# A change to a kernel

A Trainium2 kernel in raw Bass. Each change is traced through the code before it is run; then its result is given, and at the end why.

## The inputs

From the reference program:

~~~python
kernel_name = 'mk_audio_tower_d2_tok_audfeat2048_r4_8ef179'
~~~

The reference program's inputs, by name, type and shape:

~~~text
x: float32 [128, 96, 512]
L0_attn_wq: float32 [512, 512]
L0_attn_wk: float32 [128, 512]
L0_attn_wv: float32 [128, 512]
L0_attn_wo: float32 [512, 512]
L0_ffn_w1: float32 [1365, 512]
L0_ffn_w3: float32 [1365, 512]
L0_ffn_w2: float32 [512, 1365]
L1_attn_Wq: float32 [512, 512]
L1_attn_Wk: float32 [512, 128]
L1_attn_Wv: float32 [512, 128]
L1_attn_Wo: float32 [512, 512]
L1_ffn_gate_up_packed: int32 [2816, 64]
L1_ffn_gate_up_scales: float16 [4, 2816]
L1_ffn_down_packed: int32 [512, 176]
L1_ffn_down_scales: float16 [11, 512]
~~~

## The kernel

This version passes the check below. Parts that the changes do not touch are left out, as marked.

~~~python
import math
import numpy as np
import concourse.bass as bass
from concourse import mybir
from collections import namedtuple
from contextlib import ExitStack
F32 = mybir.dt.float32
F16 = mybir.dt.float16
BF16 = mybir.dt.bfloat16
I32 = mybir.dt.int32
ALU = mybir.AluOpType
ACT = mybir.ActivationFunctionType
AX = mybir.AxisListType
def run(step, first, last):
    for n in range(first, last + 1):
        step(n // 2, n % 2)
# ... lines 17 to 20 left out
def wait(eng, sem, count):
    if not isinstance(count, int) or count > 0:
        eng.wait_ge(sem, count)
def wait_alone(eng, passed, sem, count):
    if not isinstance(count, int) or count > 0:
        eng.wait_ge(sem, count)
        if not isinstance(count, int):
# ... lines 28 to 38 left out
def inside(t, tiles):
    return not isinstance(t, int) or 0 <= t < tiles
# ... lines 41 to 45 left out
def token_mixer(nc, sb, ps, sem, qk_dram, vt_dram, ident_dram, rden_dram, h_dram, SEQS=128):
    C, T = 32, qk_dram.shape[2]
    P = 128
    B = P // C
    NT = T // P
    TILES = SEQS // B
    SCALE = float(C) ** -0.5
    PARTS = 3
    KS = PARTS * C
    KM = KS + 2
    SLOTS = B * NT
    HALF = SLOTS // 2
    USES = SLOTS + 2
# ... lines 59 to 66 stand in the diff
    qk = [sb(f"tm_qk{i}", [P, 2, B, T], F16) for i in range(2)]
    vt = [sb(f"tm_vt{i}", [P, NT, C, B], F32) for i in range(2)]
    ones = sb("tm_ones", [P, C], F32)
    negmax = [sb(f"tm_negmax{i}", [P, SLOTS], F32) for i in range(2)]
    mrow = [sb(f"tm_mrow{i}", [HALF, 2, P], F16) for i in range(2)]
    prob = [sb(f"tm_prob{i}", [P, NT, T], F32) for i in range(B)]
    nd = [sb(f"tm_nd{i}", [P, 2, T], F32) for i in range(2)]
    dens = [sb(f"tm_dens{i}", [P, E], F32) for i in range(2)]
# ... lines 75 to 89 left out
    s1_read = sem("tm_s1_read")
# ... lines 91 to 95 left out
    added_done = sem("tm_added_done")
    last_added = sem("tm_last_added")
    sums_done = sem("tm_sums_done")
    values_out = sem("tm_values_out")
    sums_out = sem("tm_sums_out")
    dens_in = [sem(f"tm_dens_in{i}") for i in range(2)]
    rden_done = sem("tm_rden_done")
    rden_out = [sem(f"tm_rden_out{i}") for i in range(2)]
# ... lines 104 to 113 stand in the diff
        return 2 * pair + q, half
    def place(m):
        return m if m < 2 else m + 1 if m < 10 else m + 2
    def store_rows(eng, passed, t, u):
        wait_alone(eng, passed, norm_done, t + 1)
        eng.dma_start(h_dram[bass.ds(t * P, P), :], nd[u][:, 0, :]).then_inc(stored[u], 16)
    def turned(pair):
        return 2 if pair else 11
    def use(t, p):
        if isinstance(t, int) and t == 0:
            return p - (p > 2)
        if isinstance(t, int) and t == TILES:
            return USES * t - 1
        return USES * t + p - 1
    def freed(t, p):
        q = BEFORE[p]
        if not isinstance(t, int):
# ... lines 131 to 133 left out
        if q < 0:
            return use(t - 1, q + USES) + 1 if t > 0 else 0
        return use(t, q) + 1
    def sums_bank(t):
        if isinstance(t, int) and t == TILES - 1:
            return s2[:, 0, 0, :]
        return s1[:, SUMS_BANK, :]
    def sync(sp):
        sp.dma_start(ident[:, :], ident_dram).then_inc(ident_in, 16)
        sp.wait_ge(ones_set, 3)
        def stack(t, u, b):
            if inside(t, TILES):
                wait_alone(sp, sp_passed, xlo_done, t + 1)
                wait_alone(sp, sp_passed, s2_ready, 8 * (t - 2) + 4 * (b // 2) + 4)
                c = slice(b * C, (b + 1) * C)
                for g, (lo, hi) in enumerate(((0, 2), (0, 3), (1, 2))):
                    sp.dma_start(qk[u][g * C:(g + 1) * C, :, b, :],
                                 xs[u][c, lo:hi + 1:hi - lo, :]).then_inc(stacked[u][b], 16)
        def maxima(t, u, pair):
            if inside(t, TILES):
                wait_alone(sp, sp_passed, s1_read, use(t + pair, turned(pair)) + 1)
                for part in range(2):
                    sp.dma_start(qk[u][KS + part:KS + part + 1, 0, 2 * pair:2 * pair + 2, :]
                                 .rearrange("o b (i t) -> o (b i) t", i=NT),
                                 mrow[pair][:, part, :]).then_inc(mrow_in[pair], 16)
        def inverses(t, u, half):
            if inside(t, TILES):
                wait_alone(sp, sp_passed, rden_done, t + 1)
                wait_alone(sp, sp_passed, rows_in[u], 16 * half)
                sp.dma_start(rden_dram[u].rearrange("b (a e) -> (b a) e", e=E), rden[u][:, :])\
                    .then_inc(rden_out[u], 16)
        def inverse_rows(t, u, half):
            if inside(t, TILES):
                wait_alone(sp, sp_passed, rden_out[u], 16 * (half + 1))
                wait_alone(sp, sp_passed, norm_done, t - 1)
                sp.dma_start(rows[u][:, :], rden_dram[u].unsqueeze(1).broadcast_to([B, C, T]))\
                    .then_inc(rows_in[u], 16)
        def store(t):
            store_rows(sp, sp_passed, t, t % 2)
# ... lines 173 to 185 stand in the diff
    def all_rows(sp):
        for u in range(2):
            sp.wait_ge(stored[u], 16 * (TILES // 2))
    def gpsimd(pool):
        def x_lo(t, u):
            if inside(t, TILES):
                wait(pool, xhi_done, t + 1)
# ... lines 193 to 198 left out
                    .then_inc(norm_done, 1)
        def add(t, b):
            if inside(t, TILES):
                wait(pool, exp_done, 8 * t + (3, 4, 7)[b])
                wait(pool, sums_done, t)
                pool.tensor_tensor(added[b][:, :, :], prob[b][:, 0:2, :], prob[b][:, 2:4, :], ALU.add)\
                    .then_inc(added_done, 1)
# ... lines 206 to 215 stand in the diff
        def load(t, u):
            if inside(t, TILES):
                wait_alone(act, act_passed, xlo_done, t - 1)
                act.dma_start(xqk[u][:, :, :], qk_dram[bass.ds(t * P, P)]).then_inc(qk_in[u], 16)
        def load_values(t, u):
            if inside(t, TILES):
                wait_alone(act, act_passed, pv_done, 4 * (t - 1))
                act.dma_start(vt[u][:, :, :, :].rearrange("p j c b -> p j (c b)"),
                              vt_dram[bass.ds(t * T, T), :].rearrange("(j p) n -> p j n", p=P)).then_inc(v_in[u], 16)
        def store(t, u):
            if inside(t, LATE):
                store_rows(act, act_passed, t, u)
# ... lines 228 to 245 left out
        def copy_values(t, u, half):
# ... lines 247 to 250 left out
        def copy_sums(t, u):
            if inside(t, TILES):
                wait(act, sums_done, t + 1)
                nc.scalar.copy(nd[u][:, 1, :], sums_bank(t)).then_inc(sums_out, 1)
        def denominators(t, u):
            if inside(t, TILES):
                wait_alone(act, act_passed, sums_out, t + 1)
# ... lines 258 to 278 stand in the diff
            dve.memset(qk[u][KS:KM, 1, :, :], 1.0).then_inc(ones_set, 1)
        dve.memset(ones[:, :], 1.0).then_inc(ones_set, 1)
        def maxes(t, u, m):
            if inside(t, TILES):
                p = place(m)
                wait(dve, s1_ready, use(t, p) + 1)
                nc.vector.tensor_reduce(negmax[u][:, m:m + 1], s1[:, BANK[p], :], AX.X, ALU.max,
                                        negate=True).then_inc(s1_read, 1)
        def maxima_parts(t, pair):
            if inside(t, TILES):
                p = turned(pair)
                turn = s1[0:HALF, BANK[p], 0:P]
                wait(dve, s1_ready, use(t + pair, p) + 1)
# ... lines 292 to 294 left out
                nc.vector.tensor_tensor(mrow[pair][:, 1, :], turn, mrow[pair][:, 0, :],
                                        ALU.subtract).then_inc(s1_read, 1)
        def inverse_sums(t, u, half):
            if inside(t, TILES):
                wait(dve, dens_in[u], 16 * (half + 1))
                wait(dve, rden_out[u], 16 * half)
                nc.vector.reciprocal(rden[u][:, :], dens[u][:, :]).then_inc(rden_done, 1)
        def add_last(t):
            if inside(t, TILES):
                wait(dve, exp_done, 8 * t + 8)
# ... lines 305 to 311 stand in the diff
                pair = MAXIMA_AT.get(g)
# ... lines 313 to 322 stand in the diff
        pe.wait_ge(ones_set, 3)
        def scores_for_max(t, u, half, m):
            if inside(t, TILES):
                b, i = divmod(m, NT)
                if i == 0:
                    wait(pe, stacked[u][b], 48 * (half + 1))
                wait(pe, s1_read, freed(t, place(m)))
                if place(m) == FIRST_BEHIND_SUMS:
                    wait(pe, sums_out, t - 1)
                nc.tensor.matmul(s1[:, BANK[place(m)], :], qk[u][0:KS, 0, b, i * P:(i + 1) * P],
                                 qk[u][0:KS, 1, b, :], start=True, stop=True).then_inc(s1_ready, 1)
        def maxima(t, u, pair):
            if inside(t, TILES):
                p = turned(pair)
                wait(pe, s1_read, freed(t + pair, p))
                nc.tensor.transpose(s1[0:HALF, BANK[p], 0:P], negmax[u][:, HALF * pair:HALF * (pair + 1)],
                                    ident[:, :]).then_inc(s1_ready, 1)
# ... lines 340 to 363 left out
        def sum_probs(t, j):
            if inside(t, TILES):
                if j == 0:
                    wait(pe, added_done, 3 * (t + 1))
                    wait(pe, last_added, t + 1)
                    if isinstance(t, int) and t == TILES - 1:
                        wait(pe, exp_done, 8 * t + 8)
                    elif isinstance(t, int) and t == TILES - 2:
# ... lines 372 to 385 stand in the diff
                pair = MAXIMA_AT.get(g)
                if pair is not None:
# ... lines 388 to 400 stand in the diff
                      PreviousStage(rows_ready, all_rows, (s1_read, USES * TILES), (values_out, TILES), (sums_out, TILES), exps_done))
def attention(nc, sb, ps, sem, pre, h_dram, out_dram, wqkv_dram, wo_dram, const, HKV, D, rope, before, stage, TILES=32):
    P, L, DM = 128, 32, 512
    R = 4
    B = P // L
    KT = DM // P
    G = HKV // 2
# ... lines 408 to 424 left out
    if rope:
# ... lines 426 to 486 left out
    def sync(sp):
        consts = [(ident, "ident"), (ident16, "ident16"), (select, "select"), (bias, pre + "bias"),
                  (own, "own")]
        if rope:
            consts += [(cos, "cos"), (sin, "sin")]
        def prepare(i):
            if i <= KT:
                load_weights(sp, i)
            else:
                for dst, name in consts:
                    sp.dma_start(dst[:], const[name]).then_inc(c_in, 16)
        def load(t, u):
            if inside(t, TILES):
                wait_alone(sp, s["sp_passed"], s["xn_done"], t - 1)
                if isinstance(t, int) and t < FROM + 5:
# ... lines 502 to 507 left out
        def store(t, u):
            if inside(t, TILES):
                wait_alone(sp, s["sp_passed"], s["out_done"], t + 1)
                sp.dma_start(out_dram[bass.ds(t * P, P), :], hout[u][:, :]).then_inc(stored[u], 16)
        def step(k, u, later=None):
            n = 2 * k + u
            load(n + 5, 1 - u)
            if later is not None:
                later(n + 5 - TILES)
            store(n - 2, u)
            load_residual(n, u)
# ... lines 519 to 524 left out
    def gpsimd(pool):
        def prepare(i):
            if i < KT + 1:
                weights_low(pool, i)
            else:
                pool.wait_ge(c_in, 16 * (7 if rope else 5))
                pool.wait_ge(set_up, 8)
# ... lines 532 to 536 left out
        def cross(t, u, part):
            if inside(t, TILES) and rope:
# ... lines 539 to 548 left out
        def rotate(t, part):
            if inside(t, TILES) and rope:
# ... lines 551 to 559 left out
                pool.tensor_tensor(rot[:, cols], turned[:, cols], crossed[:, cols], ALU.add)\
                    .then_inc(s["rot_done"], 1)
        def q_lo(t, u):
            if inside(t, TILES):
                wait_alone(pool, s["pool_passed"], s["qhi_done"], t + 1)
                src = rot if rope else qkv[u]
# ... lines 566 to 582 left out
        def step(k, u, later=None):
            n = 2 * k + u
            inverse_deviation(n + 4, u)
            if later is not None:
                later(n + 3 - TILES)
            cross(n + 2, u, 0)
            rotate(n + 2, 0)
            cross(n + 2, u, 1)
            rotate(n + 2, 1)
            q_lo(n + 2, u)
            values(n + 1, 1 - u)
        return prepare, step
    def scalar(act):
        def prepare(i):
            if i < KT:
                act.wait_ge(w_in[i], 16)
                nc.scalar.copy(wqkv[0][:, i, :], wstage[:, i, :]).then_inc(w_hi, 1)
            elif i == KT:
                act.wait_ge(wo_in, 16)
                nc.scalar.copy(wo[0][:, :, :], wostage[:, :].rearrange("p (r n) -> p r n", r=R)).then_inc(w_hi, 1)
            else:
                act.wait_ge(set_up, 8)
# ... lines 605 to 638 left out
        def copy_q(t, u):
            if inside(t, TILES):
                wait(act, s["q_ready"], t + 1)
                wait(act, s["qlo_done"], t - 1)
                wait(act, s["klo_done"], t - 1)
                wait(act, s["v_done"], 2 * (t - 1))
                nc.scalar.copy(qkv[u][:, 0:DQ], bankB[:, 0:DQ]).then_inc(s["q_copied"], 1)
        def copy_kv(t, u):
            if inside(t, TILES):
                wait(act, s["kv_ready"], t + 1)
                nc.scalar.copy(qkv[u][:, DQ:DALL], bankC[:, 0:2 * DKV]).then_inc(s["kv_copied"], 1)
# ... lines 650 to 662 left out
        def q_hi(t, u):
            if inside(t, TILES):
                if rope:
# ... lines 666 to 669 left out
                src = rot if rope else qkv[u]
                nc.scalar.copy(qs[:, :, :, 0, :], src[:, 0:DQ].rearrange("p (h r d) -> p r h d", h=HKV, r=R))\
                    .then_inc(s["qhi_done"], 1)
        def k_hi(t, u):
            if inside(t, TILES):
                if rope:
                    wait(act, s["rot_done"], 2 * t + 2)
                else:
                    wait(act, s["kv_copied"], t + 1)
                wait(act, s["kT_ready"], t)
                src = rot if rope else qkv[u]
                nc.scalar.copy(kp[:, 0, :, :, :], src[:, DQ:DQ + DKV].rearrange("p (h d) -> p h d", h=HKV)
                               .unsqueeze(2).broadcast_to([P, HKV, 2, D])).then_inc(s["khi_done"], 1)
        def x_normalised(t, u):
            if inside(t, TILES):
                wait(act, s["offset_done"], t + 1)
# ... lines 686 to 702 stand in the diff
            k_hi(n + 2, u)
# ... lines 704 to 710 stand in the diff
                weights_low(dve, i)
            elif i == KT + 1:
                dve.memset(minus_half[:, :], -0.5).then_inc(set_up, 1)
                for i in range(4):
                    dve.memset(kT[:, i // 2, i % 2, :, :, :], 0.0).then_inc(set_up, 1)
                dve.memset(vlo[0][:, :, :, D], 0.0)
                dve.memset(vlo[1][:, :, :, D], 0.0).then_inc(set_up, 1)
            else:
                dve.wait_ge(c_in, 16 * (7 if rope else 5))
                for u in range(2):
                    nc.vector.tensor_copy(vhi[u][:, :, :, D], own[:, :].unsqueeze(1).broadcast_to([P, HKV, B]))\
                        .then_inc(set_up, 1)
# ... lines 723 to 730 left out
        def variance_eps(t, u):
            if inside(t, TILES):
                wait(dve, s["mv_done"], t + 1)
                nc.vector.tensor_scalar(veps[u][:, :], mv[u][:, 1:2], EPS, None, ALU.add)\
# ... lines 735 to 740 left out
        def residual(t, u, half):
            if inside(t, TILES):
# ... lines 743 to 745 left out
                nc.vector.tensor_tensor(hout[u][:, :], bankB[:, :], hres[u][:, :], ALU.add)\
# ... lines 747 to 770 left out
        def turn(t, u, part):
            if inside(t, TILES) and rope:
# ... lines 773 to 780 left out
        def inverse_sums(t):
            if inside(t, TILES):
                wait(dve, s["o_ready"], t + 1)
                nc.vector.reciprocal(rden[:, :, :, :].rearrange("p f g b -> p f (g b)"),
                                     bankO[:, :, 0:G * B * W].rearrange("p f (n w) -> p f n w", w=W)[:, :, :, D])\
                    .then_inc(s["rden_done"], 1)
# ... lines 787 to 802 left out
        def k_lo(t, u):
            if inside(t, TILES):
                src = rot if rope else qkv[u]
# ... lines 806 to 809 left out
        def step(k, u, statistics=None, normalised=None, low=None):
# ... lines 811 to 814 left out
            inverse_sums(n - 1)
# ... lines 816 to 820 left out
            if statistics is not None:
# ... lines 822 to 826 left out
            if normalised is not None:
# ... lines 828 to 830 left out
            if low is not None:
                low(n + 3 - TILES)
        return prepare, step
    def tensor(pe):
        def prepare(i):
            pe.wait_ge(c_in, 16 * (7 if rope else 5))
            pe.wait_ge(set_up, 8)
            pe.wait_ge(w_ready, KT)
            pe.wait_ge(*before.banks_abc_free)
        def transpose_q(t):
            if inside(t, TILES):
                wait(pe, s["qlo_done"], t + 1)
                wait(pe, s["qT_copied"], t)
                if isinstance(t, int) and t == 0:
# ... lines 845 to 863 left out
        def project_out(t):
            if inside(t, TILES):
                if isinstance(t, int) and t == 0:
                    wait(pe, w_ready, KT + 1)
                wait(pe, s["yTlo_done"], t + 1)
                wait(pe, s["q_copied"], t + 4 if not isinstance(t, int) else min(t + 4, TILES))
# ... lines 870 to 876 left out
        def scores(t):
            if inside(t, TILES):
# ... lines 879 to 881 left out
                if isinstance(t, int) and t == 0:
                    wait(pe, *before.bank_s_free)
                cols = NB // 2 // B
                for i in range(SB):
                    span = slice(i * NB // SB, (i + 1) * NB // SB)
                    nc.tensor.matmul(S[:, span], select[:, :], bias[:, span], start=True, stop=False)
                    blocks = [(f, b) for f in range(2) for b in range(B)]
                    mine = blocks[i * len(blocks) // SB:(i + 1) * len(blocks) // SB]
# ... lines 890 to 921 left out
        def weigh_values(t, u):
            if inside(t, TILES):
# ... lines 924 to 926 left out
                if isinstance(t, int) and t == 0:
# ... lines 928 to 934 left out
        def transpose_y(t):
            if inside(t, TILES):
                wait(pe, s["y_done"], t + 1)
                wait(pe, s["xlo_done"], t + 4 if not isinstance(t, int) else min(t + 4, TILES))
# ... lines 939 to 942 left out
        def step(k, u, rows_read=None, transpose=None):
            n = 2 * k + u
            scores(n)
            transpose_q(n + 1)
            weigh_values(n - 1, 1 - u)
            transpose_k(n + 1)
            project(n + 2, u, bankB[:, 0:DQ], slice(0, DQ), "q_ready", "out_done", n - 1)
            if rows_read is not None:
                rows_read(n + 3 - TILES)
            transpose_y(n - 1)
            project(n + 2, u, bankC[:, 0:2 * DKV], slice(DQ, DALL), "kv_ready", "kT_act", n + 2)
            transpose_probs(n)
            transpose_x(n + 3, 1 - u)
            if transpose is not None:
                transpose(n + 3 - TILES)
            project_out(n - 1)
# ... lines 959 to 962 left out
def mixer_into_attention(nc, ctx, mixer, att, ternary, down, beside, beside_scalar, beside_vector, beside_tensor,
                         rows_free):
    block = ctx.enter_context(nc.Block())
    WO = att.weights
    BEGIN, TABLES = WO + 1, WO + 2
    @block.sync
    def _(sp):
        prepare, step = att.sync(sp)
        prepare(BEGIN)
        mix, store = mixer.sync(sp)
        run(mix, -4, 3)
        loop(sp, mix, 4, 28)
        run(mix, 28, 28)
# ... lines 976 to 988 stand in the diff
        _, normalise, _, _, _ = ternary.sync(sp)
        for n in range(5, 27):
            run(step, n, n)
            beside(sp, n)
        sp.wait_ge(*rows_free)
        for n in range(27, 34):
            step(n // 2, n % 2, normalise)
    @block.gpsimd
    def _(pool):
        mix, normalise_mixed = mixer.gpsimd(pool)
        prepare, step = att.gpsimd(pool)
        run(mix, -4, 3)
        loop(pool, mix, 4, 28)
        run(mix, 28, 29)
        prepare(0)
        prepare(1)
        run(mix, 30, 30)
# ... lines 1006 to 1014 stand in the diff
        run(step, -1, 2)
        normalise_mixed(30, 0, 15)
        run(step, 3, 4)
        normalise_mixed(31, 1, 15)
        run(step, 5, 27)
        normalise, _ = ternary.gpsimd(pool)
        for n in range(28, 34):
            step(n // 2, n % 2, normalise)
            for c in {30: (0,), 31: (1, 2), 32: (3, 4), 33: (5,)}.get(n, ()):
                down.compare(pool, c)
# ... lines 1025 to 1031 stand in the diff
            run(mix, i, i)
        loop(act, mix, WO, 28)
        att.load_weights(act, WO)
        run(mix, 28, 28)
        prepare(0)
        prepare(1)
        run(mix, 29, 29)
# ... lines 1039 to 1049 stand in the diff
        denominators(31, 1)
        run(step, -1, 0)
        for n in range(1, 29):
            run(step, n, n)
            beside_scalar(act, n)
        normalise, _ = ternary.scalar(act)
        for n in range(29, 34):
            step(n // 2, n % 2, normalise)
            beside_scalar(act, n)
    @block.vector
    def _(dve):
        mix, inverse_sums, add_last = mixer.vector(dve)
        prepare, step = att.vector(dve)
        prepare(BEGIN)
        run(mix, -4, 3)
        prepare(TABLES)
        loop(dve, mix, 4, 28)
        run(mix, 28, 29)
# ... lines 1068 to 1081 stand in the diff
        mix, sum_probs = mixer.tensor(pe)
# ... lines 1083 to 1093 stand in the diff
        rows_read, normalise, _, _ = ternary.tensor(pe)
        for n in range(1, 34):
            step(n // 2, n % 2, rows_read, normalise)
            beside_tensor(pe, n)
def load_ternary(eng, src, stage, arrived, j):
    P = 128
    K, M = src.shape
    rows = min(P, K - j * P)
    eng.dma_start(stage[0:rows, j * M:(j + 1) * M], src[j * P:j * P + rows, :]).then_inc(arrived, 16)
def ternary_weights(nc, sb, sem, att, sources, stage, arrived, targets, scales, bounds):
# ... lines 1104 to 1108 left out
    spare, spare2 = att.spare[0][:, :].bitcast(F16), att.spare[1][:, :, :].rearrange("p j n -> p (j n)").bitcast(F16)
# ... lines 1110 to 1115 left out
    total = att.spare[2][:, :].bitcast(F32)[:, 0:15]
# ... lines 1117 to 1122 left out
    def sum_block(act, i, j):
        act.wait_ge(*att.weights_done)
# ... lines 1125 to 1130 left out
    def sum_blocks(dve, c):
        if c < last // 2:
            dve.wait_ge(arrived[2], 32 * (c + 1))
            nc.vector.tensor_reduce(rows[:, 2, c:c + 1], stage[2][:, 2 * c * M2:2 * (c + 1) * M2], AX.X, ALU.add,
                                    apply_absolute_value=True).then_inc(summed2, 1)
        else:
            dve.wait_ge(arrived[2], 16 * (last + 1))
            nc.vector.tensor_reduce(last_rows[0:rest, :], stage[2][0:rest, last * M2:(last + 1) * M2], AX.X, ALU.add,
                                    apply_absolute_value=True).then_inc(summed2, 1)
    def totals(pe, tiles):
        pe.wait_ge(summed, 8)
        pe.wait_ge(summed2, last // 2 + 1)
        pe.wait_ge(att.spare[3], tiles)
# ... lines 1144 to 1148 left out
    def set_bounds(dve):
        dve.wait_ge(totalled, 1)
        nc.vector.tensor_reduce(sums[:, :], total.rearrange("p (i c) -> p i c", i=3), AX.X, ALU.add).then_inc(added, 1)
# ... lines 1152 to 1215 left out
class Fp4Weights:
    def __init__(self, nc, sb, sem, packed, scales, targets, const, plain=()):
# ... lines 1218 to 1221 left out
        self.is_scaled = [not (which == 0 and j in plain) for which, j, _, _ in self.chunks]
# ... lines 1223 to 1248 left out
    def load(self, eng, n):
        if 0 <= n < len(self.chunks):
            which, j, c, cols = self.chunks[n]
            _, v = self.views(n)
# ... lines 1253 to 1259 left out
    def vector_code(self, dve, n):
        if 0 <= n < len(self.chunks):
            _, v = self.views(n)
# ... lines 1263 to 1270 left out
    def vector_sign(self, dve, n):
        if 0 <= n < len(self.chunks):
            _, v = self.views(n)
# ... lines 1274 to 1277 left out
    def vector_join(self, dve, n):
        if 0 <= n < len(self.chunks):
            _, v = self.views(n)
            dve.wait_ge(self.prepared, 4 * n + 2)
            self.nc.vector.tensor_tensor(v(self.value), v(self.value), v(self.bend), ALU.add)\
# ... lines 1283 to 1288 left out
    def scalar_prepare(self, act, n):
        if 0 <= n < len(self.chunks):
            _, v = self.views(n)
# ... lines 1292 to 1310 left out
    def scalar_high(self, act, n):
        if 0 <= n < len(self.chunks):
            (hi, _), v = self.views(n)
            act.wait_ge(self.valued, n + 1)
            self.nc.scalar.copy(hi, v(self.value)).then_inc(self.high, 1)
    def pool_value(self, pool, n):
        if 0 <= n < len(self.chunks):
            _, v = self.views(n)
# ... lines 1319 to 1324 left out
            pool.tensor_tensor(v(self.value), v(self.value), v(self.code).bitcast(F32), ALU.add)\
# ... lines 1326 to 1330 left out
def feed_forward(nc, early_sb, sb, ps, sem, h_dram, out_dram, gate, up, down, scales, const, HID, fp4, att, down_ready, GROUPS=8):
# ... lines 1332 to 1336 left out
    TILES = GROUPS * NT
# ... lines 1338 to 1365 left out
    def rows_bank(g):
        return px if g else att.bankA
# ... lines 1368 to 1372 left out
    def sync(sp):
        def prepare():
            sp.dma_start(ident[:, :], const["ident"]).then_inc(c_in, 16)
        def normalise(i):
            if 0 <= i < NT + 2:
                att.rows_ready(sp, i)
# ... lines 1379 to 1389 left out
        def store(g, i):
            if inside(g, GROUPS):
                t = NT * g + i
                wait_alone(sp, s["sp_passed"], s["out_done"], t + 1)
                sp.dma_start(out_dram[bass.ds(t * P, P), :], hout[i % 2][:, :]).then_inc(stored[i % 2], 16)
        def step(n, u):
            for m in range(MT):
                q = slot(n, m)
                if q is not None:
                    if q == 0:
                        fp4.load(sp, 0)
                    fp4.load(sp, q + 1)
                if m == 0:
                    residual(n - 1, 0)
                    residual(n - 1, 1)
                    if n:
                        load(n + 1, 0)
                        load(n + 1, 1)
                if m == 3:
                    load(n + 1, 2)
                if m == 5:
                    load(n + 1, 3)
                if m - 2 in down_at:
                    finish(n - 1, down_at.index(m - 2))
        def finish(g, i):
            store(g, i)
# ... lines 1416 to 1418 left out
    def gpsimd(pool):
# ... lines 1420 to 1429 left out
        def step(n, u, extra=None):
            for m in range(MT):
                q = slot(n, m)
                if q is not None:
                    fp4.pool_value(pool, q - 1)
                if m + 3 in norm_at:
                    inverse_deviation(n + 1, norm_at.index(m + 3))
                if extra is not None:
                    extra(m)
        return normalise, step
    def scalar(act):
# ... lines 1441 to 1463 left out
        def step(n, u, extra=None):
            for m in range(MT):
                q = slot(n, m)
                gate_act(n, m, u)
                if m:
                    hidden_hi(n, m - 1, u)
                if q is not None:
                    fp4.scalar_high(act, q - 3)
                if m in norm_at:
                    x_hi(n + 1, norm_at.index(m), 1 - u)
                if q is not None:
                    fp4.scalar_prepare(act, q)
                if extra is not None:
                    extra(m)
            hidden_hi(n, MT - 1, u)
        return normalise, step
    def vector(dve):
# ... lines 1481 to 1505 left out
        def row_stats(g, i, half):
            if inside(g, GROUPS):
# ... lines 1508 to 1513 left out
                nc.vector.tensor_scalar(veps[u][:, :], mv[u][:, 1:2], EPS, None, ALU.add)\
# ... lines 1515 to 1527 left out
        def finish(g, i):
            if inside(g, GROUPS):
# ... lines 1530 to 1533 left out
                nc.vector.scalar_tensor_tensor(hout[u][:, :], pz[u][:, :], scales[:, 2:3], hres[u][:, :],
                                               ALU.mult, ALU.add).then_inc(s["out_done"], 1)
        def step(n, u, extra=None):
            for m in range(MT):
# ... lines 1538 to 1541 left out
                if q is not None:
# ... lines 1543 to 1546 left out
                if q is not None:
# ... lines 1548 to 1555 left out
                if q is not None:
                    fp4.vector_low(dve, q - 3)
                if extra is not None:
# ... lines 1559 to 1561 left out
    def tensor(pe):
# ... lines 1563 to 1565 left out
        def normalise(i):
            if 0 <= i < NT:
                y_done, tiles = att.done["yTlo_done"]
# ... lines 1569 to 1583 left out
        def transpose_x(g, i):
            if inside(g, GROUPS):
# ... lines 1586 to 1590 left out
                for j in range(KT):
                    last = nc.tensor.transpose(rows_bank(g)[:, j * P:(j + 1) * P], xn[i % 2][:, j * P:(j + 1) * P],
                                               (ident if g else att.ident)[:, :])
# ... lines 1594 to 1607 left out
        def step(n, u):
            for m in range(MT):
                gate_up(n, m, u)
                if m in down_at:
                    finish(n - 1, down_at.index(m), 1 - u)
                if m in norm_at:
                    transpose_x(n + 1, norm_at.index(m))
# ... lines 1615 to 1619 left out
def feed_forward_fp4(nc, sb, ps, sem, h_dram, out_dram, gate, up, down, HID, unit_scales, unit_scales_in,
# ... lines 1621 to 1625 left out
    TILES = GROUPS * NT
# ... lines 1627 to 1665 left out
    def wait_bank(pe, g, m, i):
        at = len(uses) * g + uses.index((m, i)) - 4
        if at >= 0 and uses[at % len(uses)][0] is None and at // len(uses) == GROUPS - 1:
# ... lines 1669 to 1672 left out
        if m is None:
# ... lines 1674 to 1676 left out
    def sync(sp):
# ... lines 1678 to 1687 left out
        def store(g, i):
            if inside(g, GROUPS):
                t = NT * g + i
                wait_alone(sp, s["sp_passed"], s["out_done"], t + 1)
                sp.dma_start(out_dram[bass.ds(t * P, P), :], hout[i % 2][:, :]).then_inc(stored[i % 2], 16)
# ... lines 1693 to 1696 left out
        def step(n):
            residual(n - 1, 0)
            residual(n - 1, 1)
            load(n + 1, 2)
            load(n + 1, 3)
            store(n - 1, 0)
            residual(n - 1, 2)
            load(n + 2, 0)
            store(n - 1, 1)
            residual(n - 1, 3)
            load(n + 2, 1)
            store(n - 1, 2)
            store(n - 1, 3)
# ... lines 1710 to 1713 left out
    def gpsimd(pool):
# ... lines 1715 to 1735 left out
        def sum_parts(g, m, which):
            if inside(g, GROUPS):
# ... lines 1738 to 1740 left out
                pool.tensor_tensor(to[:, :], to[:, :], other[:, :], ALU.add).then_inc(s["sum_done"], 1)
        def step(n):
            for m in range(MT):
                sum_parts(n, m, 0)
                if m + 1 in norm_at:
                    x_low(n + 1, norm_at.index(m + 1))
                if m in mean_at:
                    inverse_rms(n - 1, mean_at.index(m))
                sum_parts(n, m, 1)
                if m + 3 in norm_at:
                    inverse_deviation(n + 1, norm_at.index(m + 3))
        return normalise, step
    def scalar(act):
        def prepare():
            act.wait_ge(*unit_scales_in)
            nc.scalar.copy(factor[:, :, :], unit_scales[:, :, :]).then_inc(set_up, 1)
# ... lines 1757 to 1836 left out
    def vector(dve):
# ... lines 1838 to 1845 left out
        def join_part(g, m, which, j):
            if inside(g, GROUPS):
# ... lines 1848 to 1851 left out
                nc.vector.scalar_tensor_tensor(to[:, :], bank_of(m, i)[:, :], factor[:, which * MT + m, j:j + 1],
                                               to[:, :], ALU.mult, ALU.add).then_inc(s["join_done"], 1)
# ... lines 1854 to 1867 left out
        def row_stats(g, i):
            if inside(g, GROUPS):
# ... lines 1870 to 1875 left out
                nc.vector.tensor_scalar(veps[u][:, :], mv[u][:, 1:2], EPS, None, ALU.add)\
# ... lines 1877 to 1884 left out
        def mean_square(g, i):
            if inside(g, GROUPS):
                wait(dve, s["sq_done"], NT * g + i + 1)
                nc.vector.tensor_scalar(ms[i % 2][:, :], ssum[i % 2][:, :], 1.0 / DM, RMS_EPS, ALU.mult, ALU.add)\
                    .then_inc(s["ms_done"], 1)
        def output(g, i):
            if inside(g, GROUPS):
# ... lines 1892 to 1895 left out
                nc.vector.scalar_tensor_tensor(hout[u][:, :], zc[i][:, :], rinv[u][:, :], hres[u][:, :],
                                               ALU.mult, ALU.add).then_inc(s["out_done"], 1)
        def step(n):
            for m in range(MT):
                before = (n, m - 1) if m else (n - 1, MT - 1)
                join_part(n, m, 0, 1)
                hidden(*before)
                join_part(n, m, 0, 3)
                hidden_lo(*before)
                if m in mean_at:
                    mean_square(n - 1, mean_at.index(m))
                join_part(n, m, 1, 1)
                if m + 2 in norm_at:
                    x_normalised(n + 1, norm_at.index(m + 2))
                join_part(n, m, 1, 3)
                if m in out_at:
                    output(n - 1, out_at.index(m))
                if m + 3 in norm_at:
                    row_stats(n + 1, norm_at.index(m + 3))
# ... lines 1915 to 1962 left out
        def step(n):
            for m in range(MT):
                lagging = (n, m - LAG) if m >= LAG else (n - 1, MT + m - LAG)
                for which in range(2):
                    for j in range(KT):
                        i = 4 * which + j
                        products_of(n, m, which, j)
                        for c in range(3 * i // 2, 3 * (i + 1) // 2):
                            project(*lagging, c)
                if m in norm_at:
                    transpose_x(n + 1, norm_at.index(m))
        return rows_read, normalise, begin, step
    return sync, gpsimd, scalar, vector, tensor, all_rows
def feed_forwards_and_attention(nc, ctx, earlier, down, ternary, fp4, att, unit, load_scales):
    block = ctx.enter_context(nc.Block())
    WO = att.weights
    BEGIN, TABLES = WO + 1, WO + 2
# ... lines 1980 to 1982 left out
    def _(sp):
        prepare_f, _, tern, residual, finish = ternary.sync(sp)
        prepare, step = att.sync(sp)
# ... lines 1986 to 1992 left out
        prepare(BEGIN)
# ... lines 1994 to 2007 left out
        att.all_rows(sp)
# ... lines 2009 to 2012 left out
    def _(pool):
        _, tern = ternary.gpsimd(pool)
        prepare, step = att.gpsimd(pool)
        normalise, step_u = unit_gpsimd(pool)
        def weights_low(m):
            if 5 <= m <= 5 + WO:
# ... lines 2019 to 2022 left out
        prepare(BEGIN)
        run(step, -5, 5)
        loop(pool, step, 6, 26)
        for n in range(26, 34):
            step(n // 2, n % 2, normalise)
        for n in range(9):
            step_u(n)
# ... lines 2030 to 2036 stand in the diff
                prepare(m - 3)
        earlier.all_rows(act)
        for i in range(WO + 1):
            att.load_weights(act, i)
        tern(0, 0, weights_high)
        act.wait_ge(*att.weights_done)
        for n in range(1, LAST + 1):
            tern(n, n % 2)
        prepare(BEGIN)
# ... lines 2046 to 2054 left out
    def _(dve):
        _, _, _, tern, finish = ternary.vector(dve)
        prepare, step = att.vector(dve)
# ... lines 2058 to 2066 left out
        prepare(BEGIN)
# ... lines 2068 to 2082 left out
    def _(pe):
        _, _, tern, finish = ternary.tensor(pe)
        prepare, step = att.tensor(pe)
        rows_read, normalise, begin, step_u = unit_tensor(pe)
# ... lines 2087 to 2089 left out
        prepare(BEGIN)
# ... lines 2091 to 2100 left out
def three_bf16(a):
    parts, rest = [], np.asarray(a, np.float64)
    for _ in range(3):
# ... lines 2104 to 2107 left out
def constants():
    P, L, B = 128, 32, 4
# ... lines 2110 to 2134 left out
    out["sin"] = np.stack([-np.sin(angle), np.sin(angle)], axis=1).astype(np.float32)
# ... lines 2136 to 2146 left out
class Region:
    def __init__(self, nc, start, end=None):
        self.nc, self.start, self.at, self.end, self.where = nc, start, start, end, {}
    def __call__(self, name, shape, dt):
# ... lines 2151 to 2154 left out
        assert self.end is None or self.at <= self.end
# ... lines 2156 to 2158 left out
def audio_tower(nc, x, weights, const, out):
# ... lines 2160 to 2163 left out
    with ExitStack() as outer:
# ... lines 2165 to 2169 left out
        with ExitStack() as staged:
            with ExitStack() as ctx:
                sem = semaphores(nc, ctx, "")
                with ExitStack() as freed:
                    mixer = token_mixer(nc, lambda *a: freed.enter_context(nc.sbuf_tensor(*a)),
                                        lambda *a: freed.enter_context(nc.psum_tensor(*a)), sem,
# ... lines 2176 to 2178 left out
                with ExitStack() as banks:
                    bank = lambda name, *a: banks.enter_context(nc.psum_tensor("a0_" + name, *a))
                    first = attention(nc, right, bank, a0_sem, "a0_", h[0], h[1], weights["qkv0"], weights["o0"], const,
                                      8, 16, True, mixer.before, right)
                tern = [outer.enter_context(nc.sbuf_tensor(f"tern{i}", [P, (w.shape[0] + P - 1) // P, w.shape[1]], F16))
# ... lines 2184 to 2191 left out
                def load_stages(sp, n):
                    for i, j in TERNARY_LOADS.get(n, ()):
# ... lines 2194 to 2207 left out
                with ExitStack() as banks:
                    bank = lambda name, *a: banks.enter_context(nc.psum_tensor(name, *a))
# ... lines 2210 to 2215 left out
                mixer_into_attention(nc, ctx, mixer, first, ternary, down, load_stages, *beside)
        with ExitStack() as ctx:
# ... lines 2218 to 2227 left out
            at_home = lambda name, *a: homes.get(name, decoded)("a1_" + name, *a)
            with ExitStack() as banks:
                order = (("bankA", [P, 512], F32), ("bankB", [P, 512], F32), ("bankC", [P, 512], F32),
                         ("bankD", [P, 1024], F16), ("bankS", [P, 1024], F32), ("bankO", [P, 2, 512], F32))
                bank = {name: banks.enter_context(nc.psum_tensor("a1_" + name, *a)) for name, *a in order}
                att = attention(nc, at_home, lambda name, *a: bank[name], named(sem, "a1_"), "a1_", h[2], h[3],
# ... lines 2234 to 2238 left out
            extra = lambda name, *a: homes.get(name, gates)("f1_" + name, *a)
            rows = Region(nc, rows.start, decoded.start)
            scales_in = sem("scales_in")
            unit = feed_forward_fp4(nc, named(rows, "f1_"), lambda name, *a: ctx.enter_context(nc.psum_tensor("f1_" + name, *a)),
                                    named(sem, "f1_"), h[3], y, gu[:, :, 0:HID], gu[:, :, HID:], dn, HID, gate_scales,
                                    (scales_in, 16), ternary.minus_half, extra, att)
            feed_forwards_and_attention(nc, ctx, first, down, ternary, fp4, att, unit,
# ... lines 2246 to 2277 left out
~~~

## The check

Each version is built for the chip and then run in the instruction-level simulator with its race detector on. The run must end, and the outputs must be finite and agree with the reference within bounds. A version can fail by a data race, a semaphore race, a deadlock, NaN or inf, wrong values, a read of memory that it has not written, or a refusal by the build. The simulator fills memory that was never written with NaN and refuses most reads of bytes that still belong to an earlier tile. The race detector takes semaphore waits and drains, with what follows from them, as order. Queue order serves between TensorE's matmuls and transposes, except in the row-tile case below; on another engine it does not order a compute instruction's write after an earlier compute instruction's read, whatever the distance. It also counts as data races, when nothing orders them, two engines on one PSUM bank and 32-partition quadrant, reads included; two matmuls from different row tiles of one tiling mode into one bank and quadrant; and two Pool instructions in which different Q7 cores both read or both write the same 16 partitions, the cores being counted from each operand's start partition. A wait on an engine's compute instruction covers its earlier compute instructions. Most reads of SBUF or PSUM bytes last written under another tensor's name are refused, padding included.

## Change 1, to the kernel above

~~~diff
--- before.py
+++ after.py
@@ -59,8 +59,8 @@
     BANKS = 3
     LEAD = 17
     E = B * T // P
-    BANK = (1, 2, 0, 1, 2, 0, 1, 0, 1, 0, 1, 0, 1, 2, 0, 1, 2, 0)
-    SUMS_BANK, FIRST_BEHIND_SUMS = 2, 13
+    BANK = (1, 2, 0, 1, 2, 0, 1, 2, 0, 1, 0, 1, 0, 1, 0, 1, 2, 0)
+    SUMS_BANK, LAST_BEFORE_SUMS, FIRST_BEHIND_SUMS = 2, 7, 16
     ident = sb("tm_ident", [P, P], F32)
     xqk = [sb(f"tm_xqk{i}", [P, 2, T], F32) for i in range(2)]
     xs = [sb(f"tm_xs{i}", [P, 4, T], F16) for i in range(2)]
@@ -104,10 +104,10 @@
     rows_in = [sem(f"tm_rows_in{i}") for i in range(2)]
     norm_done = sem("tm_norm_done")
     stored = [sem(f"tm_stored{i}") for i in range(2)]
-    LATE = TILES - 2
+    LATE = TILES - 3
     MAXIMA_AT = {9: 0, 1: 1}
-    VALUES_AT = {14: (0, 0), 0: (1, 1), 2: (1, 2), 4: (1, 3)}
-    SUMS_AT = {5: 0, 7: 1}
+    VALUES_AT = {14: (0, (0, 1)), 4: (1, (2, 3))}
+    SUMS_AT = {9: (0, 1)}
     BEFORE = [max(q for q in range(p - USES, p) if BANK[q % USES] == BANK[p]) for p in range(USES)]
     def unit(i):
         pair, half, q = i // 4, i % 4 // 2, i % 2
@@ -173,13 +173,13 @@
         def step(k, u):
             n = 2 * k + u
             stack(n + 1, 1 - u, 2)
+            maxima(n, u, 1)
+            inverses(n - 2, u, k - 1)
+            stack(n + 1, 1 - u, 3)
             inverse_rows(n - 2, u, k - 1)
-            maxima(n, u, 1)
-            stack(n + 1, 1 - u, 3)
             stack(n + 2, u, 0)
             maxima(n + 1, 1 - u, 0)
             stack(n + 2, u, 1)
-            inverses(n - 1, 1 - u, k + u - 1)
         return step, store
     def rows_ready(sp, t):
         sp.wait_ge(stored[t % 2], 16 * (t // 2 + 1))
@@ -206,10 +206,10 @@
         def step(k, u):
             n = 2 * k + u
             add(n - 1, 2)
+            add(n, 0)
+            add(n, 1)
             if not isinstance(n, int) or n < TILES:
                 normalise(n - 2, u, k - 1)
-            add(n, 0)
-            add(n, 1)
             x_lo(n + 3, 1 - u)
         return step, normalise
     def scalar(act):
@@ -258,21 +258,23 @@
                 wait_alone(act, act_passed, rden_done, t - 1)
                 act.dma_start(dens[u][:, :], nd[u][0:P:C, 1, :].rearrange("b (a e) -> b a e", e=E))\
                     .then_inc(dens_in[u], 16)
-        def step(k, u):
+        def step(k, u, between=None):
             n = 2 * k + u
             for i in range(8):
                 exps(n, i)
                 if i == 2:
                     copy_values(n - 1, 1 - u, k + u - 1)
                     load_values(n + 1, 1 - u)
-                if i == 3:
+                if i == 0:
+                    store(n - 3, 1 - u)
+                if i == 4:
                     copy_sums(n - 1, 1 - u)
                     denominators(n - 1, 1 - u)
-                if i == 4:
+                if i == 5:
                     x_hi(n + 3, 1 - u, k + 1 + u)
-                if i == 5:
                     load(n + 4, u)
-                    store(n - 2, u)
+                if between is not None:
+                    between(i)
         return step, copy_values, copy_sums, denominators
     def vector(dve):
         for u in range(2):
@@ -305,7 +307,7 @@
                 wait(dve, sums_done, t)
                 nc.vector.tensor_tensor(added[B - 1][:, :, :], prob[B - 1][:, 0:2, :], prob[B - 1][:, 2:4, :],
                                         ALU.add).then_inc(last_added, 1)
-        def step(k, u):
+        def step(k, u, between=None):
             n = 2 * k + u
             for g in range(SLOTS):
                 ahead, m = divmod(g + LEAD, SLOTS)
@@ -313,10 +315,12 @@
                 if pair is not None:
                     maxima_parts(n + 1 - pair, pair)
                 maxes(n + ahead, (u + ahead) % 2, m)
+                if g == 1:
+                    inverse_sums(n - 2, u, k - 1)
                 if g == 2:
                     add_last(n - 1)
-                if g == 14:
-                    inverse_sums(n - 1, 1 - u, k + u - 1)
+                if between is not None:
+                    between(g)
         return step, inverse_sums, add_last
     def tensor(pe):
         pe.wait_ge(ident_in, 16)
@@ -372,14 +376,14 @@
                         wait(pe, s1_read, use(t + 1, 16) + 1)
                         wait(pe, sums_out, t)
                     else:
-                        wait(pe, s1_read, use(t + 2, 4) + 1)
+                        wait(pe, s1_read, use(t + 2, LAST_BEFORE_SUMS) + 1)
                 out = sums_bank(t)
                 for b in range(B):
                     last = nc.tensor.matmul(out[C * b:C * (b + 1), :], ones[:, :], added[b][:, j, :],
                                             start=j == 0, stop=j == 1)
                 if j == 1:
                     last.then_inc(sums_done, 1)
-        def step(k, u):
+        def step(k, u, between=None):
             n = 2 * k + u
             for g in range(SLOTS):
                 ahead, m = divmod(g + LEAD, SLOTS)
@@ -388,13 +392,16 @@
                     maxima(n + 1 - pair, (u + 1 - pair) % 2, pair)
                 scores_for_max(n + ahead, (u + ahead) % 2, k + (u + ahead) // 2, m)
                 scores(n, u, g)
-                behind, j = VALUES_AT.get(g, (0, None))
-                if j is not None:
+                behind, blocks = VALUES_AT.get(g, (0, ()))
+                for j in blocks:
                     sum_values(n - behind, (u + behind) % 2, k - behind + (u and behind), j)
                 if g in SUMS_AT and not (isinstance(n, int) and n == TILES):
-                    sum_probs(n - 1, SUMS_AT[g])
-                if isinstance(n, int) and n == TILES - 1 and g == SLOTS - 1:
+                    for j in SUMS_AT[g]:
+                        sum_probs(n - 1, j)
+                if isinstance(n, int) and n == TILES - 1 and g == 12:
                     pe.wait_ge(sums_out, n)
+                if between is not None:
+                    between(g)
         return step, sum_probs
     exps_done = (exp_done, 8 * TILES)
     return MixerStage(sync, gpsimd, scalar, vector, tensor,
@@ -686,17 +693,21 @@
                 wait(act, s["xT_ready"], t - 1)
                 nc.scalar.activation(xn[u][:, :], hin[u][:, :], ACT.Identity, scale=rstd[u][:, :],
                                      bias=shift_by[u][:, :]).then_inc(s["xn_done"], 1)
+        def copy_projected(t, u):
+            copy_q(t, u)
+            copy_kv(t, u)
         def step(k, u, later=None):
             n = 2 * k + u
             copy_qT(n + 1)
             copy_kT(n + 1)
-            if rope:
+            if rope and n + 2:
                 copy_q(n + 2, u)
             exps(n)
             y_hi(n - 1)
             if not rope:
                 copy_q(n + 2, u)
-            copy_kv(n + 2, u)
+            if not rope or n + 2:
+                copy_kv(n + 2, u)
             probs_hi(n)
             q_hi(n + 2, u)
             x_hi(n + 3, 1 - u)
@@ -704,7 +715,7 @@
             x_normalised(n + 4, u)
             if later is not None:
                 later(n + 3 - TILES)
-        return prepare, step
+        return prepare, step, copy_projected
     def vector(dve):
         def prepare(i):
             if i < KT + 1:
@@ -976,13 +987,16 @@
         run(step, -5, -5)
         run(mix, 29, 29)
         run(step, -4, -4)
-        run(mix, 30, 31)
-        run(step, -3, 0)
+        run(mix, 30, 30)
+        run(step, -3, -3)
+        run(mix, 31, 31)
+        run(step, -2, 0)
         run(mix, 32, 32)
         run(step, 1, 1)
         run(mix, 33, 33)
         run(step, 2, 2)
         run(step, 3, 4)
+        store(29)
         store(30)
         store(31)
         mixer.before.all_rows(sp)
@@ -1006,9 +1020,8 @@
         prepare(2)
         prepare(3)
         prepare(BEGIN)
-        run(step, -5, -4)
+        run(step, -5, -3)
         run(mix, 31, 31)
-        run(step, -3, -3)
         run(mix, 32, 32)
         run(step, -2, -2)
         prepare(WO)
@@ -1025,7 +1038,7 @@
     @block.scalar
     def _(act):
         mix, copy_values, copy_sums, denominators = mixer.scalar(act)
-        prepare, step = att.scalar(act)
+        prepare, step, copy_projected = att.scalar(act)
         run(mix, -4, -1)
         for i in range(WO):
             att.load_weights(act, i)
@@ -1039,11 +1052,15 @@
         prepare(2)
         prepare(3)
         run(mix, 30, 30)
-        prepare(WO)
         prepare(BEGIN)
         run(step, -5, -4)
-        run(mix, 31, 31)
-        run(step, -3, -3)
+        prepare(WO)
+        def between(i):
+            if i == 2:
+                run(step, -3, -3)
+            if i == 7:
+                copy_projected(0, 0)
+        mix(31 // 2, 1, between)
         copy_values(31, 1, 15)
         run(step, -2, -2)
         copy_sums(31, 1)
@@ -1068,14 +1085,18 @@
         run(step, -5, -5)
         run(mix, 30, 30)
         run(step, -4, -4)
-        run(mix, 31, 31)
-        run(step, -3, -3)
+        def between(g):
+            if g == 6:
+                run(step, -3, -3)
+        mix(31 // 2, 1, between)
         add_last(31)
         run(step, -2, 0)
-        inverse_sums(31, 1, 15)
+        inverse_sums(30, 0, 15)
         statistics, normalised, low, _, _ = ternary.vector(dve)
         for n in range(1, 34):
             step(n // 2, n % 2, statistics, normalised, low)
+            if n == 1:
+                inverse_sums(31, 1, 15)
             beside_vector(dve, n)
     @block.tensor
     def _(pe):
@@ -1083,11 +1104,15 @@
         prepare, step = att.tensor(pe)
         run(mix, -4, 3)
         loop(pe, mix, 4, 28)
-        run(mix, 28, 31)
-        prepare(BEGIN)
-        run(step, -3, -3)
+        run(mix, 28, 30)
+        def between(g):
+            if g == 4:
+                prepare(BEGIN)
+                run(step, -3, -3)
+            if g == 13:
+                run(step, -2, -2)
+        mix(31 // 2, 1, between)
         run(mix, 32, 32)
-        run(step, -2, -2)
         sum_probs(31, 0)
         sum_probs(31, 1)
         run(step, -1, 0)
@@ -2030,7 +2055,7 @@
     @block.scalar
     def _(act):
         _, tern = ternary.scalar(act)
-        prepare, step = att.scalar(act)
+        prepare, step, _ = att.scalar(act)
         unit_prepare, normalise, step_u = unit_scalar(act)
         def weights_high(m):
             if 3 <= m <= 3 + WO:
~~~

### Trace

1. Diff, in order.
- `BANK`, `SUMS_BANK, LAST_BEFORE_SUMS, FIRST_BEHIND_SUMS`: rotation of three `s1` banks; sums now sit between uses 7 and 16.
- `LATE` 30 to 29; `VALUES_AT`, `SUMS_AT` regrouped (g 14, 4 and g 9).
- Mixer SP step: `inverses` now for n-2, beside `inverse_rows(n-2)`.
- Mixer Pool step: both adds before `normalise(n-2)`.
- Mixer scalar step: `store(n - 3, 1 - u)` at i 0 instead of `store(n - 2, u)` at i 5; `copy_sums` at i 4; `x_hi` and `load` at i 5; hook `between`.
- Mixer vector step: `inverse_sums(n-2)` at g 1; hook.
- Tensor: wait constant, loops over blocks, last `sums_out` wait at g 12; hook.
- Attention scalar: `copy_projected`; `copy_q`/`copy_kv` skipped at n = -2 with rope.
- Block interleavings: SP gains `store(29)`; SP, Pool, Act, DVE and PE move attention step -3 about mixer step 31, and PE moves step -2 too; the second attention unpacks three values.

2. Bank rotation. `place(m)` gives 0, 1, 3..10, 12..17; turned uses are 2 and 11. At g the tensor step issues m = g+1 of tile n+1, so g 6 gives p 8 and g 9 gives turned p 11, then m 10 at p 12. New banks at p 8..15 are 0,1,0,1,0,1,0,1, so bank 2 is idle between p 7 and p 16. Does `sum_probs(n-1)` at g 9 overwrite unread scores? It waits `s1_read` at `use(t + 2, 7) + 1`, t+2 = n+1, which is tile n+1's last bank-2 use before the sums. Closed by that line. The next user is p 16, m 14, g 13, guarded by `wait(pe, sums_out, t - 1)` with t = n+1, so n copies, the last being tile n-1. Closed.

3. Does `copy_sums` at i 4 stall PE in a circle? Act passes `exps(n,4)`, which needs units 8 and 9 at the most, then waits `sums_done` n from g 9. PE needs `sums_out` n only at g 13. Added inputs for tile n-1 come from Pool's first item and DVE g 2, both needing `exp_done` of tile n-1. No circle in a middle trip, n = 10. The exact `scores` wait is left out.

4. Inverse chain, middle trip n = 10. Act `denominators(8)` is issued in step 9. DVE step 10, g 1: `inverse_sums(8)` waits `dens_in[0]` at 16*5; half is k-1 = 4, matching tile 8. SP step 10: `inverses(8)` waits `rden_done` 9, then `inverse_rows(8)` waits `rden_out[0]` 80 and `norm_done` 7. Pool step 10: `normalise(8)`. Act step 11, i 0: `store(8, 0)` waits `norm_done` 9. Its producers lie in step 10, whose adds need `exp_done` 84 and `sums_done` 10. Both are before Act step 11. The steady state advances.

5. Buffer reuse of `nd`. There are two: `nd = [... for i in range(2)]`. The row store reads `nd[u][:, 0, :]`, and `copy_values(t, u, half)` refills the value half for tile t. In step n the call is `copy_values(n - 1, 1 - u, k + u - 1)`, whose last argument equals (n-1)//2. `stored[u]` at 16*half is exactly "tile t-2 has left". The waits in lines 247 to 250 are left out; the question is whether the store of t-2 is issued early enough for whichever wait stands there. Middle trip n = 10: `store(7, 1)` at i 0, `copy_values(9, 1, 4)` at i 2. Tiles 1, 3, 5, 7 give 64 = 16*4. Good.

6. Last trips. Step 30: `store(27,1)`, then `copy_values(29,1,14)`: tiles 1..27 odd give 14. Good. Step 31: `store(28,0)`, which `inside(t, LATE)` with LATE = 29 admits, then `copy_values(30,0,15)`: tiles 0..28 even give 15. Good. Then, outside the step, Act issues `copy_values(31, 1, 15)`, which needs tile 29 stored, since tiles 29 and 31 share `nd[1]`. Formerly `store(n - 2, u)` in step 31 stored 29 on Act before this. Now no Act step stores it: step 32 is never run on Act, and LATE refuses 29.

7. Who stores 29? Only SP: `run(step, 3, 4)`, then `store(29)`. SP order ahead of it: mix 31, step -2..0, mix 32, step 1, mix 33, step 2, steps 3 and 4. Can SP reach it while Act stands at `copy_values(31, 1, 15)`? SP attention step -1 runs `load(4, ...)`, whose printed wait is `wait_alone(sp, s["sp_passed"], s["xn_done"], t - 1)`, so `xn_done` >= 3. The third `xn_done` comes from `x_normalised(n + 4, u)` with n+4 = 2, in Act step -2. On Act, `run(step, -2, -2)` follows `copy_values(31, 1, 15)`. Before it only steps -5, -4, -3 ran, giving tiles -1, 0, 1, so `xn_done` = 2.

8. So with a wait on `stored[1]` >= 240 in `copy_values`, Act waits for SP's `store(29)`, and SP waits for `xn_done` 3 from Act. Could the `between` hook help? It runs step -3 and `copy_projected(0, 0)` only. Does Pool or DVE raise either? `stored` is raised only by `store_rows`; `xn_done` is shown raised only by Act. The circle is closed.

9. If the unseen lines held no such wait, the copy would overwrite `nd[1][:, 0, :]` ahead of a store DMA that SP can issue only after Act step -2, and tile 29's rows would be lost. The `half` argument has no other evident use, and the passing version, with an asynchronous store on the Act queue, needed a completion wait before reuse. The Trainium skill's page on DMA says the completion semaphore is the ordering available to the author. The circle is therefore the expected form.

10. Remaining places. `copy_q` and `copy_kv` skipped at n = -2 are supplied by `copy_projected(0, 0)` after i 7 of mixer step 31; PE step -2 runs at g 13 of that step, after units 0..13. `exps(31,7)` needs g 15, which follows PE step -2. What that PE step needs from Act, such as `xT` copies for tile 0, comes from steps up to -3 at i 2; part of that code is left out. `inverse_sums(31)` after DVE step 1 precedes SP `inverses(31)` in mix 33, which follows SP step 1; no further circle was established. The three-value unpack matches in both blocks.

11. Weighing: the bank rotation and inverse chain hold. The handover of tile 29's store from Act to SP does not: it is placed behind loads that depend on Act work queued after `copy_values(31, 1, 15)`. This holds on every schedule. The forecast is a deadlock, with tile 29's rows lost from `nd[1]` as the alternative if the hidden wait were absent.

Verdict before the run: it deadlocks (chance of passing: 5 in 100).

### Result

The version deadlocked.

~~~text
DeadlockException: Deadlock detected!
simulate(): machine quiescent with 17 timeline(s) still parked — deadlock:
  core 0 I-2469: parked on SemWait { wait: SyncWait { sync_type: semaphore, id: 140, ant_name: Some("tm_stored1"), wait_mode: sem_ge_imm, wait_value: Some(240), wait_reg: None }, receive_overhead_ns: 8 }
  core 0 I-4442: parked on SemWait { wait: SyncWait { sync_type: semaphore, id: 163, ant_name: Some("a0_xhi_done"), wait_mode: sem_ge_imm, wait_value: Some(2), wait_reg: None }, receive_overhead_ns: 7 }
  core 0 I-503: parked on SemWait { wait: SyncWait { sync_type: semaphore, id: 161, ant_name: Some("a0_xn_done"), wait_mode: sem_ge_imm, wait_value: Some(3), wait_reg: None }, receive_overhead_ns: 0 }
[cut]
~~~

## Trying a fix

Steps 7 and 8 found this circle. I-2469 waits for `tm_stored1` at 240, as `copy_values(31, 1, 15)` would; I-503 waits for `a0_xn_done` at 3, the printed wait of SP's `load(4)`. The cut message shows 163 (`a0_xhi_done`) at 2, likely downstream. `store(29)` must precede SP's step -1.

~~~diff
--- before.py
+++ after.py
@@ -991,4 +991,5 @@
         run(step, -3, -3)
         run(mix, 31, 31)
+        store(29)
         run(step, -2, 0)
         run(mix, 32, 32)
@@ -997,5 +998,4 @@
         run(step, 2, 2)
         run(step, 3, 4)
-        store(29)
         store(30)
         store(31)
~~~

`store(29)` now waits only for `norm_done` 30, from Pool's mixer step 31. Its rows come from SP's mixer step 31 just ahead, and its adds need exponentials that Act issues before `copy_values(31, 1, 15)`. The total on `stored[1]` stays 16 stores. The risk is SP's step -2 held behind this wait, should left-out work in mixer step 31 need tile 3's load, or a race in the moved attention steps that the deadlock hid. A pass is likelier than not. Chance of passing: 77 in 100.

The patched version passed the check.

The run confirms that moving `store(29)` ahead of SP's step -2 opens the circle, and shows no second fault; the patched version was not run on a chip. The patch cures the fault and keeps the change. SP's step -2 can no longer overlap the wait for `norm_done` 30. "`store(29)` must precede SP's step -1" holds only for a store on SP: Act could issue it ahead of `copy_values(31, 1, 15)`.

## Why change 1 failed

The deciding rule is from the code and the message: each in-order queue waits for an increment queued behind the other's wait. The first kernel was protected by `store(n - 2, u)` in Act's step 31, ahead of the refill of the same buffer. A chip would hang too (not run): neither semaphore has another source in the printed code.

The trace in hindsight. Steps 5 to 8 decided it, with the true cause. The message confirms both waits; that only two `xn_done` increments had come follows from the code.

Step 3 is false in "Added inputs for tile n-1 come from Pool's first item and DVE g 2": Pool's first item is only `add(n - 1, 2)`; `add(n, 0)` and `add(n, 1)` of the previous Pool step supply the other two. The conclusion there stands.

Steps 3 and 10 guessed at the left-out unit order, and step 8 at the left-out wait in `copy_values`; the message settles that wait. Step 9's overwrite applies only if that wait were absent; the patched version has neither it nor the circle.

To carry over. When a use of a buffer is handed from one in-order queue to another, list what the new queue must wait for ahead of it, and check that none of it depends, directly or through other queues, on work queued behind a wait for that use.
